# A change to a kernel

A Trainium2 kernel in raw Bass. Each change is traced through the code before it is run; then its result is given, and at the end why.

## The inputs

From the reference program:

~~~python
kernel_name = 'mk_gnn_ffn_d1_gnn_r32_57d9bd'
~~~

The reference program's inputs, by name, type and shape:

~~~text
x: float32 [3125, 256]
src: int32 [53125]
dst: int32 [53125]
edge_type_16: int32 [53125]
edge_weight1: float32 [53125, 1]
L0_gnn_weight: float32 [16, 256, 256]
L0_ffn_Wr: float32 [256, 8]
L0_ffn_br: float32 [8]
L0_ffn_W1: float32 [8, 256, 512]
L0_ffn_b1: float32 [8, 512]
L0_ffn_W2: float32 [8, 512, 256]
L0_ffn_b2: float32 [8, 256]
L0_ffn_gamma: float32 [256]
L0_ffn_beta: float32 [256]
~~~

## The kernel

This version passes the check below. Parts that the changes do not touch are left out, as marked.

~~~python
import numpy as np
import concourse.bass as bass
from concourse import mybir
from contextlib import ExitStack
F32 = mybir.dt.float32
F32R = mybir.dt.float32r
I32 = mybir.dt.int32
U32 = mybir.dt.uint32
ALU = mybir.AluOpType
ACT = mybir.ActivationFunctionType
AX = mybir.AxisListType
P = 128
N_NODES, D = 3125, 256
N_RELS = 16
N_EDGES = 53125
N_EXPERTS, D_FF, TOP_K = 8, 512, 2
LN_EPS = 1e-5
CAPACITY = float(-(-N_NODES * 5 // (4 * N_EXPERTS)))
KH = D // P
NT = -(-N_NODES // P)
LAST = N_NODES - (NT - 1) * P
TROW = N_RELS * D
NCG = TROW // 512
CHUNK = 512
NCH = -(-N_EDGES // CHUNK)
CT = CHUNK // P
TAIL = N_EDGES - (NCH - 1) * CHUNK
SLOTS = 4
WIN = 64
# ... lines 30 to 35 stand in the diff
NQ = TOP_K * NF
NU = NQ // 2
# ... lines 38 to 43 stand in the diff
    table = nc.dram_tensor("table", [NT * P * N_RELS, D], F32, kind="Internal").ap()
    table_tiles = table.rearrange("(t p r) d -> t p (r d)", p=P, r=N_RELS)
    ctx = ExitStack()
    with ctx:
        base = [16512]
        def region(nbytes):
            at = base[0]
# ... lines 51 to 53 left out
        def at(name, shape, dtype, offset):
            return nc.alloc_sbuf_tensor_at(name, shape, dtype, offset=offset)
        def sb(name, shape, dtype=F32):
            return at(name, shape, dtype, region(4 * int(np.prod(shape[1:]))))
        def sem(name):
            return ctx.enter_context(nc.semaphore(name))
        x = sb("x", [P, NT, D])
        acc = sb("acc", [P, KH, ACOLS])
        ident = sb("ident", [P, P])
        minus_half = sb("minus_half", [P, LG])
        eps = sb("eps", [P, LG])
        gamma = sb("gamma", [P, D])
        beta = sb("beta", [P, D])
        wr = sb("wr", [P, KH, N_EXPERTS])
        b1t = sb("b1t", [P, N_EXPERTS * NF])
        b1s = sb("b1s", [P, NQ])
        stat = sb("stat", [P, LG, 6])
# ... lines 71 to 79 stand in the diff
        iota = sb("iota", [P, WIN])
        idx_col = sb("idx_col", [P, NCH, CT], I32)
        norm_col = sb("norm_col", [P, NCH, CT])
        idx_now = sb("idx_now", [P, SLOTS, CT], I32)
        w0_row = sb("w0_row", [1, NCH + 1], I32)
# ... lines 85 to 91 stand in the diff
        r_big = region(65536)
        w_hi = at("w_hi", [P, NCG, KH, 512], F32R, r_big)
        w_lo = at("w_lo", [P, NCG, KH, 512], F32R, r_big + 32768)
        w1_hi = at("w1_hi", [P, TOP_K, KH, D_FF], F32R, r_big)
        w1_lo = at("w1_lo", [P, TOP_K, KH, D_FF], F32R, r_big + 8192)
        w2_hi = at("w2_hi", [P, NQ, D], F32R, r_big + 16384)
# ... lines 98 to 104 stand in the diff
        z = at("z", [P, 2, 2, D], F32, r_cols)
        r_sel = region(4096)
        sel = at("sel", [P, SLOTS, CT, WIN], F32, r_sel)
# ... lines 108 to 110 left out
        t_stage = at("t_stage", [P, 2, TROW], F32, r_stage)
        xl = at("xl", [P, 2 * NG, D], F32, r_stage)
        fb_iota = at("fb_iota", [P, NFB, FBW], F32, r_stage + 1600)
# ... lines 114 to 117 left out
        src_rows = at("src_rows", [NCH, CHUNK], I32, r_gather)
        rel_rows = at("rel_rows", [NCH, CHUNK], I32, r_gather + 2048)
        dst_rows = at("dst_rows", [NCH, CHUNK], I32, r_gather + 4096)
        norm_rows = at("norm_rows", [NCH, CHUNK], F32, r_gather + 6144)
# ... lines 122 to 127 left out
        b1_rows = sb("b1_rows", [N_EXPERTS * NF, P])
        w0_rows = sb("w0_rows", [NCH, 2])
        ones = sb("ones", [P, P])
        mean_sum = sb("mean_sum", [P, KH, NT])
# ... lines 132 to 136 left out
        w_cols = sb("w_cols", [P, TOP_K])
        b2c = sb("b2c", [P, D])
# ... lines 139 to 148 stand in the diff
        pool_step = sem("pool_step")
        consts_ready = sem("consts_ready")
        whi_ready, wlo_even, wlo_odd = sem("whi_ready"), sem("wlo_even"), sem("wlo_odd")
        stat_ready, mv_ready, rstd_ready, xn_ready = sem("stat_ready"), sem("mv_ready"), sem("rstd_ready"), sem("xn_ready")
        tp_ready, hthi_ready, htlo_ready = sem("tp_ready"), sem("hthi_ready"), sem("htlo_ready")
        mm_done, even_out, odd_out = sem("mm_done"), sem("even_out"), sem("odd_out")
        t_written = [sem("t_written0"), sem("t_written1")]
        edge_math, dve_meta, meta_tp, meta_copied = sem("edge_math"), sem("dve_meta"), sem("meta_tp"), sem("meta_copied")
        idx_copied, acc_zeroed = sem("idx_copied"), sem("acc_zeroed")
        idx_now_ready = sem("idx_now_ready")
        gathered = [sem(f"gathered{k}") for k in range(SLOTS)]
        sel_ready, chunk_summed, acc_added = sem("sel_ready"), sem("chunk_summed"), sem("acc_added")
# ... lines 161 to 166 stand in the diff
        mean_ready, logits_ready, route, exp_done = sem("mean_ready"), sem("logits_ready"), sem("route"), sem("exp_done")
        idx_ready = sem("idx_ready")
        w1_got = [sem(f"w1_got{e}") for e in range(TOP_K)]
        w2_got = [sem(f"w2_got{e}") for e in range(TOP_K)]
        b2_got = sem("b2_got")
        wts_ready, wcol_ps, wcol_ready, b2_ps, b2_ready = (
            sem("wts_ready"), sem("wcol_ps"), sem("wcol_ready"), sem("b2_ps"), sem("b2_ready"))
        b1_tp, b1t_ready, b1s_ready = sem("b1_tp"), sem("b1t_ready"), sem("b1s_ready")
# ... lines 175 to 181 left out
        fin_step = sem("fin_step")
        out_written = [sem("out_written0"), sem("out_written1")]
        block = ctx.enter_context(nc.Block())
        def nop_waits(engine):
            engine.nop(nofuse=True)
        def flat(a):
            return a.rearrange("(c e) -> c e", e=CHUNK)
        @block.sync
# ... lines 190 to 201 stand in the diff
            sp.dma_start(x[full:LAST, NT - 1, :], x_in[(NT - 1) * P + full:N_NODES, :]).then_inc(x_in_sem, 16)
            def store_table(t, b):
# ... lines 204 to 213 stand in the diff
                sp.dma_start(w1_raw[:, k, :, :], w1_in.rearrange("e (h p) f -> e p h f", p=P)[e]
                             ).then_inc(w1_got[k], 16)
                sp.dma_start(w2_raw[:, k * NF:(k + 1) * NF, :], w2_in.rearrange("e (j p) d -> e p j d", p=P)[e]
                             ).then_inc(w2_got[k], 16)
                sp.dma_start(b2_pair[0:1, k, :], b2_in[bass.ds(e, 1), :]).then_inc(b2_got, 16)
            def store_out(gi, b, full_group):
                sp.wait_ge(o_ready, gi + 1)
# ... lines 221 to 233 left out
        def _(pool):
            steps = [0]
            def after(ins):
                steps[0] += 1
                ins.then_inc(pool_step, 1)
                pool.wait_ge(pool_step, steps[0])
            nc.gpsimd.memset(x[:, NT - 1, :], 0.0).then_inc(x_zeroed, 1)
            pool.wait_ge(x_zeroed, 1)
            lo = NCH // 32 * 32
# ... lines 243 to 252 left out
            def rstd_pool(var, out_ap, n, half, ready, step_at):
                nc.gpsimd.tensor_tensor(var_eps[:, 0:n], var, eps[:, 0:n], ALU.add).then_inc(pool_step, 1)
                pool.wait_ge(pool_step, step_at)
                nc.gpsimd.tensor_tensor(out_ap, var_eps[:, 0:n], half, ALU.pow).then_inc(ready, 1)
# ... lines 257 to 259 left out
            for c in range(1, NCG, 2):
                pool.wait_ge(w_in_sem[c], 16 * KH)
                pool.wait_ge(whi_ready, c + 1)
                nc.gpsimd.tensor_tensor(w_lo[:, c, :, :], w_raw[:, c, :, :], w_hi[:, c, :, :].bitcast(F32),
                                        ALU.subtract).then_inc(wlo_odd, 1)
            pool.wait_ge(mv_ready, 2)
            pool.wait_ge(rstd_ready, 1)
# ... lines 267 to 272 stand in the diff
            base_steps = steps[0]
            def rstd_tile(t, b):
# ... lines 275 to 283 left out
            nc.gpsimd.memset(acc[:], 0.0).then_inc(acc_zeroed, 1)
            pool.wait_ge(edges_in, 4 * 3 * 16)
            nc.gpsimd.tensor_copy(srcf_rows[:], src_rows[:])
            nc.gpsimd.tensor_copy(relf_rows[:], rel_rows[:])
# ... lines 288 to 294 stand in the diff
                nop_waits(pool)
                for j in range(CT):
# ... lines 297 to 306 left out
            for k in range(SLOTS):
                pool.wait_ge(gathered[k], 64 * (NCH // SLOTS))
            pool.wait_ge(chunk_summed, NCH + SLOTS)
            missed = pool.value_load(w0_row[0:1, NCH:NCH + 1], min_val=0, max_val=1)
            with pool.If(missed):
                with pool.Fori(0, NCH) as c:
                    pool.wait_ge(fb_summed, c * NFB)
                    nc.gpsimd.tensor_copy(idx_now[:, 0, :], idx_col[:, bass.ds(c, 1), :].rearrange("p a b -> p (a b)")
                                          ).then_inc(fb_step, 1)
# ... lines 316 to 340 stand in the diff
                                        ).then_inc(xlb_ready, 1)
            def rstd_out(gi, b, n, step_at):
# ... lines 343 to 345 left out
            def finish(gi, b, n):
# ... lines 347 to 349 left out
                bc = lambda a: a[:].unsqueeze(1).to_broadcast([P, n, D])
                nc.gpsimd.tensor_tensor(ob, zb, bc(gamma), ALU.mult).then_inc(fin_step, 1)
                pool.wait_ge(fin_step, gi * 2 + 1)
# ... lines 353 to 359 stand in the diff
                pool.wait_ge(w2hi_ready, k + 1)
                half = slice(k * NF, k * NF + NF)
                nc.gpsimd.tensor_tensor(w2_lo[:, half, :], w2_raw[:, half, :], w2_hi[:, half, :].bitcast(F32),
                                        ALU.subtract).then_inc(w2lo_ready, 1)
            pool.wait_ge(b2_ready, 1)
            pool.wait_ge(bc_in, 32)
            pool.wait_ge(xl_ready, NT)
            add_b2(0, 2)
            base_steps = steps[0]
# ... lines 369 to 383 left out
            step(12, 0)
            finish(12, 0, 1)
# ... lines 386 to 405 stand in the diff
            def evacuate(t, b, c):
                act.wait_ge(mm_done, t * NCG + (c + 1))
                nc.scalar.activation(t_stage[:, b, c * 512:(c + 1) * 512], bank[c % 4][:], ACT.Copy
                                     ).then_inc(even_out, 1)
            act.wait_ge(w_in_sem[0], 16 * KH)
            nc.scalar.activation(w_hi[:, 0, :, :], w_raw[:, 0, :, :], ACT.Copy).then_inc(whi_ready, 1)
            hi_part(0, 0)
# ... lines 413 to 434 stand in the diff
            act.wait_ge(meta_tp, 1)
            nc.scalar.activation(idx_col[:], tile_cols(5), ACT.Copy).then_inc(idx_copied, 1)
# ... lines 437 to 468 stand in the diff
            act.wait_ge(route, 10)
            nc.scalar.activation(rt[:, 8, :], rt[:, 6, :], ACT.Exp, bias=rt[:, 7, 0:1], accum_out=rt[:, 9, 0:1]
                                 ).then_inc(exp_done, 1)
            act.wait_ge(route, 14)
            nc.scalar.activation(rt[:, 13, 0:TOP_K], rt[:, 11, 0:TOP_K], ACT.Exp, bias=rt[:, 12, 0:1],
                                 accum_out=rt[:, 14, 0:1]).then_inc(exp_done, 1)
            act.wait_ge(idx_ready, 1)
            for k in range(TOP_K):
# ... lines 477 to 483 stand in the diff
            for k in range(TOP_K):
                act.wait_ge(w2s_ready, k + 1)
                half = slice(k * NF, k * NF + NF)
                nc.scalar.activation(w2_hi[:, half, :], w2_raw[:, half, :], ACT.Copy).then_inc(w2hi_ready, 1)
# ... lines 488 to 509 left out
        def _(dve):
# ... lines 511 to 514 left out
            def stats(t, b):
                nc.vector.bn_stats(stat[:, 0, :], x[:, bass.ds(t, 1), :].rearrange("p a d -> p (a d)")
                                   ).then_inc(stat_ready, 1)
                dve.wait_ge(stat_ready, t + 1)
                nop_waits(dve)
                nc.vector.bn_aggr(mv1[:, b, :], stat[:, 0, :]).then_inc(mv_ready, 1)
            def norm(t, b):
                dve.wait_ge(rstd_ready, t + 1)
                dve.wait_ge(tp_ready, t)
                nc.vector.tensor_scalar(xn[:], x[:, bass.ds(t, 1), :].rearrange("p a d -> p (a d)"),
                                        mv1[:, b, 0:1], rstd1[:, bass.ds(t, 1)],
                                        ALU.subtract, ALU.mult).then_inc(xn_ready, 1)
            def lo_part(t, b):
                dve.wait_ge(hthi_ready, t + 1)
                nc.vector.tensor_tensor(ht_lo[:, b, :], bank[4][:, 0:D], ht_hi[:, b, :].bitcast(F32), ALU.subtract
                                        ).then_inc(htlo_ready, 1)
            def evacuate(t, b, c):
                dve.wait_ge(mm_done, t * NCG + (c + 1))
                nc.vector.tensor_copy(t_stage[:, b, c * 512:(c + 1) * 512], bank[c % 4][:]).then_inc(odd_out, 1)
# ... lines 534 to 555 stand in the diff
                evacuate(t, b, 3)
                evacuate(t, b, 5)
# ... lines 558 to 566 stand in the diff
                ins.then_inc(dve_meta, 1)
                dve.wait_ge(dve_meta, meta[0])
            dve.wait_ge(edge_math, 1)
            after(nc.vector.tensor_reduce(w0_rows[:, 0:1], dstf_rows[:], AX.X, ALU.min))
            after(nc.vector.tensor_scalar(pos_rows[:], dstf_rows[:], w0_rows[:, 0:1], None, ALU.subtract))
            after(nc.vector.tensor_scalar(srcf_rows[:], dstf_rows[:], float(NO_NODE // 2), None, ALU.is_lt))
# ... lines 573 to 578 stand in the diff
            dve.wait_ge(meta_tp, 3)
            nc.vector.tensor_copy(rel_pos[:], tile_cols(6)).then_inc(meta_copied, 1)
            dve.wait_ge(meta_tp, 4)
            nc.vector.tensor_copy(dst_col[:], tile_cols(5)).then_inc(meta_copied, 1)
            dve.wait_ge(meta_tp, 5)
            nc.vector.tensor_copy(w0_row[:, 0:NCH], bank[4][0:1, 256:256 + NCH]).then_inc(meta_copied, 1)
            nc.vector.tensor_scalar(w0_row[:, NCH:NCH + 1], bank[4][0:1, 256 + NCH:257 + NCH], 0.5, None, ALU.is_gt
                                    ).then_inc(meta_copied, 1)
# ... lines 587 to 618 stand in the diff
                    dve.wait_ge(fb_added, done)
                    filled += n
                nc.vector.scalar_tensor_tensor(out=fb_norm[:], in0=rel_pos[:], scalar=float(WIN), in1=norm_col[:],
                                               op0=ALU.is_ge, op1=ALU.mult).then_inc(fb_added, 1)
                done += 1
                dve.wait_ge(fb_added, done)
                with dve.Fori(0, NCH) as c:
                    with dve.Fori(0, NFB) as w:
# ... lines 627 to 633 left out
                        for h in range(KH):
                            cols = acc[:, h, bass.ds(w * FBW, FBW)]
# ... lines 636 to 683 stand in the diff
            dve.wait_ge(logits_ready, 1)
            dve.wait_ge(consts_in, 48)
            routed(V.tensor_tensor(rt[:, 0, :], bank[5][0:1, 0:N_EXPERTS], br[:], ALU.add))
# ... lines 687 to 779 left out
            step(12, 0)
            norm_out(12, 0, 1)
# ... lines 782 to 788 stand in the diff
                mm(out_ap, a_lo, b_hi, start=first, stop=False)
                mm(out_ap, a_hi, b_lo, start=False, stop=False)
                return mm(out_ap, a_hi, b_hi, start=False, stop=last)
            def transposes(t, ready, src, bank_ap, done):
                pe.wait_ge(ready, t + 1)
                for h in range(KH):
                    last = nc.tensor.transpose(bank_ap[:, h * P:(h + 1) * P], src[:, h * P:(h + 1) * P], ident[:])
                last.then_inc(done, 1)
            def tile_a(t, b, last=False):
                pe.wait_ge(htlo_ready, t + 1)
                for c in range(NCG):
                    if c == NCG // 2 and not last:
                        transposes(t + 1, xn_ready, xn, bank[4], tp_ready)
                    pe.wait_ge(wlo_even if c % 2 == 0 else wlo_odd, c // 2 + 1)
                    pe.wait_ge(even_out if c % 2 == 0 else odd_out, t * (NCG // 2) + (c // 2 + 1))
                    for kh in range(KH):
                        rows = slice(kh * P, (kh + 1) * P)
                        done = split_product(bank[c % 4][:], ht_hi[:, b, rows], ht_lo[:, b, rows],
                                             w_hi[:, c, kh, :], w_lo[:, c, kh, :], kh == 0, kh == KH - 1)
                    done.then_inc(mm_done, 1)
# ... lines 809 to 814 left out
            def to_columns(rows, b, done):
                for j in range(CT):
                    last = nc.tensor.transpose(bank[b][:, j * NCH:(j + 1) * NCH], rows[:, j * P:(j + 1) * P],
                                               ident[0:NCH, 0:NCH])
                last.then_inc(done, 1)
# ... lines 820 to 826 stand in the diff
            pe.wait_ge(consts_ready, 1)
            mm(bank[4][0:1, 256:256 + NCH], w0_rows[:, 0:1], ident[0:NCH, 0:NCH], start=True, stop=True)
            mm(bank[4][0:1, 256 + NCH:257 + NCH], w0_rows[:, 1:2], ones[0:NCH, 0:1], start=True, stop=True
               ).then_inc(meta_tp, 1)
            pe.wait_ge(meta_copied, 5)
# ... lines 832 to 839 stand in the diff
                    for h in range(KH):
                        for j in range(CT):
# ... lines 842 to 849 stand in the diff
                        pe.wait_ge(fb_gathered, c * 64 + 64)
                        pe.wait_ge(fb_sel_ready, c * NFB + w + 1)
                        for h in range(KH):
                            for j in range(CT):
# ... lines 854 to 875 stand in the diff
                last = mm(bank[5][0:1, 0:N_EXPERTS], mean[:, h:h + 1], wr[:, h, :], start=h == 0, stop=h == KH - 1)
            last.then_inc(logits_ready, 1)
            pe.wait_ge(wts_ready, TOP_K)
            mm(bank[5][:, 16:16 + TOP_K], ones[0:1, :], rt[:, 15, 0:TOP_K], start=True, stop=True).then_inc(wcol_ps, 1)
# ... lines 880 to 897 left out
            def ffn2(gi, b, n):
                pe.wait_ge(glo_ready, gi * NU + (NU + 2))
                for s in range(n):
                    pe.wait_ge(z_ready, gi * 2 + (s + 1))
                    for q in range(NQ):
                        rows = slice(s * P, (s + 1) * P)
# ... lines 904 to 933 left out
~~~

## The check

Each version is built for the chip and then run in the instruction-level simulator with its race detector on. The run must end, and the outputs must be finite and agree with the reference within bounds. A version can fail by a data race, a semaphore race, a deadlock, NaN or inf, wrong values, a read of memory that it has not written, or a refusal by the build. The simulator fills memory that was never written with NaN and refuses most reads of bytes that still belong to an earlier tile. The race detector takes semaphore waits and drains, with what follows from them, as order. Queue order serves between TensorE's matmuls and transposes, except in the row-tile case below; on another engine it does not order a compute instruction's write after an earlier compute instruction's read, whatever the distance. It also counts as data races, when nothing orders them, two engines on one PSUM bank and 32-partition quadrant, reads included; two matmuls from different row tiles of one tiling mode into one bank and quadrant; and two Pool instructions in which different Q7 cores both read or both write the same 16 partitions, the cores being counted from each operand's start partition. A wait on an engine's compute instruction covers its earlier compute instructions. Most reads of SBUF or PSUM bytes last written under another tensor's name are refused, padding included.

## Change 1, to the kernel above

~~~diff
--- before.py
+++ after.py
@@ -30,6 +30,8 @@
 NO_NODE = 1 << 20
 FBW = 400
 NFB = -(-NT * P // FBW)
+NIT = NCH // SLOTS
+LAG = 3
 TG = 2 * P
 NG = -(-NT * P // TG)
 NF = D_FF // P
@@ -38,6 +40,7 @@
 ACOLS = NG * TG
 LG = 5
 NLG = NT // LG
+NEWTON = 11
 assert NT % 2 == 1 and NT == NLG * LG and NCH % SLOTS == 0 and NG == 13
 def gnn_ffn(nc, x_in, src_in, dst_in, rel_in, norm_in, w_in, wr_in, br_in, w1_in, b1_in, w2_in, b2_in,
             gamma_in, beta_in, out):
@@ -71,9 +74,10 @@
         mv1 = sb("mv1", [P, 2, 2])
         var_eps = sb("var_eps", [P, LG])
         rstd1 = sb("rstd1", [P, NT])
-        mv2 = sb("mv2", [P, NT, 2])
-        rstd2 = sb("rstd2", [P, NT])
-        mv2_now = sb("mv2_now", [P, LG, 2])
+        mv2 = sb("mv2", [P, 2])
+        root = sb("root", [P, 3])
+        thr_i = sb("thr_i", [NCH, 2], I32)
+        thr = sb("thr", [NCH, 2])
         mv3 = sb("mv3", [P, 2, 2, 2])
         rstd3 = sb("rstd3", [P, 2 * NG])
         iota_i = sb("iota_i", [P, WIN], I32)
@@ -85,7 +89,7 @@
         xn = sb("xn", [P, D])
         ht_hi = sb("ht_hi", [P, 2, D], F32R)
         ht_lo = sb("ht_lo", [P, 2, D], F32R)
-        acc_stage = sb("acc_stage", [P, 3, D])
+        acc_stage = sb("acc_stage", [P, D])
         xs_hi = sb("xs_hi", [P, 2, KH, TG], F32R)
         xs_lo = sb("xs_lo", [P, 2, KH, TG], F32R)
         g = sb("g", [P, 2, 2, TG])
@@ -98,7 +102,6 @@
         w2_lo = at("w2_lo", [P, NQ, D], F32R, r_big + 24576)
         g_hi = at("g_hi", [P, 2, NQ, TG], F32R, r_big + 32768)
         g_lo = at("g_lo", [P, 2, NQ, TG], F32R, r_big + 49152)
-        xn_group = at("xn_group", [P, LG, D], F32, r_big)
         r_cols = region(4096)
         rel_pos = at("rel_pos", [P, NCH, CT], F32, r_cols)
         dst_col = at("dst_col", [P, NCH, CT], F32, r_cols + 1664)
@@ -139,10 +142,8 @@
         br = sb("br", [1, N_EXPERTS])
         pos_rows = at("pos_rows", [NCH, CHUNK], F32, r_gather + 2048)
         miss_rows = at("miss_rows", [NCH, CHUNK], F32, r_gather)
-        RING = [0, 1, 0, 1, 2]
         bank = [ctx.enter_context(nc.psum_tensor(f"bank{i}", [P, 512], F32)) for i in range(8)]
-        ACC_BANKS, XL_BANKS = [bank[0], bank[1], bank[5]], [bank[2], bank[3], bank[6]]
-        x0_in, x_in_sem, edges_in, consts_in = sem("x0_in"), sem("x_in"), sem("edges_in"), sem("consts_in")
+        x0_in, x12_in, x_in_sem, edges_in, consts_in = sem("x0_in"), sem("x12_in"), sem("x_in"), sem("edges_in"), sem("consts_in")
         bc_in = sem("bc_in")
         w_in_sem = [sem(f"w_in{c}") for c in range(NCG)]
         x_zeroed, rows_filled, ident_ready = sem("x_zeroed"), sem("rows_filled"), sem("ident_ready")
@@ -161,6 +162,8 @@
         fb_step, fb_sel_ready, fb_summed, fb_added, fb_gathered = (
             sem("fb_step"), sem("fb_sel_ready"), sem("fb_summed"), sem("fb_added"), sem("fb_gathered"))
         acc_final = sem("acc_final")
+        newton = sem("newton")
+        xn2_ready = sem("xn2_ready")
         staged, acc_tp, x1_ready = sem("staged"), sem("acc_tp"), sem("x1_ready")
         stat2_ready, mv2_ready, rstd2_ready = sem("stat2_ready"), sem("mv2_ready"), sem("rstd2_ready")
         xng_ready, xl_tp, xlt_ready, xl_ready = sem("xng_ready"), sem("xl_tp"), sem("xlt_ready"), sem("xl_ready")
@@ -190,12 +193,15 @@
         def _(sp):
             sp.dma_start(x[:, 0, :], x_in[0:P, :]).then_inc(x0_in, 16)
             for c in range(NCG):
+                if c == NCG // 2:
+                    sp.dma_start(x[:, 1:3, :], x_in[P:3 * P, :].rearrange("(t p) d -> p t d", p=P)).then_inc(x12_in, 16)
                 for kh in range(KH):
                     sp.dma_start(w_raw[:, c, kh, :].rearrange("p (r o) -> p r o", r=2),
                                  w_in[2 * c:2 * c + 2, kh * P:(kh + 1) * P, :].rearrange("r p o -> p r o")
                                  ).then_inc(w_in_sem[c], 16)
-            sp.dma_start(x[:, 1:NT - 1, :],
-                         x_in[P:(NT - 1) * P, :].rearrange("(t p) d -> p t d", p=P)).then_inc(x_in_sem, 16)
+            sp.wait_ge(w_in_sem[NCG - 1], 16 * KH)
+            sp.dma_start(x[:, 3:NT - 1, :],
+                         x_in[3 * P:(NT - 1) * P, :].rearrange("(t p) d -> p t d", p=P)).then_inc(x_in_sem, 16)
             sp.wait_ge(x_zeroed, 1)
             full = LAST // 16 * 16
             sp.dma_start(x[0:full, NT - 1, :], x_in[(NT - 1) * P:(NT - 1) * P + full, :]).then_inc(x_in_sem, 16)
@@ -204,10 +210,16 @@
                 sp.wait_ge(even_out, NCG // 2 * (t + 1) + 2)
                 sp.wait_ge(odd_out, NCG // 2 * (t + 1) + 2)
                 sp.dma_start(table_tiles[t], t_stage[:, b, :]).then_inc(t_written[b], 16)
+            def store_table_in_parts(t, b):
+                for n in range(NCG // 2):
+                    sp.wait_ge(even_out, NCG // 2 * t + n + 3)
+                    sp.wait_ge(odd_out, NCG // 2 * t + n + 3)
+                    part = slice(n * 1024, (n + 1) * 1024)
+                    sp.dma_start(table_tiles[t][:, part], t_stage[:, b, part]).then_inc(t_written[b], 16)
             with sp.Fori(0, NT // 2) as i:
                 for b in range(2):
                     store_table(2 * i + b, b)
-            store_table(NT - 1, 0)
+            store_table_in_parts(NT - 1, 0)
             sp.wait_ge(idx_ready, 1)
             for k in range(TOP_K):
                 e = sp.value_load(top_i[0:1, k:k + 1], min_val=0, max_val=N_EXPERTS - 1)
@@ -267,6 +279,7 @@
             steps[0] += 1
             rstd_pool(mv1[:, 1, 1:2], rstd1[:, 1:2], 1, minus_half[:, 0:1], rstd_ready, steps[0])
             nc.gpsimd.memset(ones[:], 1.0)
+            nc.gpsimd.iota(thr_i[:, 0:1], [[0, 1]], base=0, channel_multiplier=1)
             nc.gpsimd.iota(iota_i[:], [[1, WIN]], base=0, channel_multiplier=0).then_inc(consts_ready, 1)
             pool.wait_ge(consts_ready, 1)
             nc.gpsimd.tensor_copy(iota[:], iota_i[:]).then_inc(consts_ready, 1)
@@ -288,7 +301,7 @@
             after(nc.gpsimd.tensor_copy(dstf_rows[:], dst_rows[:]))
             after(nc.gpsimd.tensor_scalar(idxf_rows[:], srcf_rows[:], float(N_RELS), 0.0, ALU.mult, ALU.add))
             nc.gpsimd.tensor_tensor(idxf_rows[:], idxf_rows[:], relf_rows[:], ALU.add).then_inc(edge_math, 1)
-            pool.wait_ge(t_written[0], 16 * (NT // 2 + 1))
+            pool.wait_ge(t_written[0], 16 * (NT // 2 + NCG // 2))
             pool.wait_ge(t_written[1], 16 * (NT // 2))
             pool.wait_ge(meta_tp, 4)
             def gather(slot, signal):
@@ -316,25 +329,6 @@
                     pool.wait_ge(fb_step, c + 1)
                     gather(0, fb_gathered)
                     pool.wait_ge(fb_gathered, c * 64 + 64)
-            base_steps = steps[0]
-            def rstd_group(gi):
-                pool.wait_ge(mv2_ready, gi + 1)
-                pool.wait_ge(rstd2_ready, gi)
-                rstd_pool(mv2[:, bass.ds(gi * LG, LG), 1], rstd2[:, bass.ds(gi * LG, LG)], LG, minus_half[:],
-                          rstd2_ready, gi + (base_steps + 1))
-            def keep_xl(gi):
-                for j in range(LG):
-                    pool.wait_ge(xng_ready, gi * LG + j + 1)
-                    last = nc.gpsimd.tensor_copy(xl[:, bass.ds(gi * LG + j, 1), :].rearrange("p a b -> p (a b)"),
-                                                 xn_group[:, j, :])
-                    last.then_inc(xl_ready, 1)
-            pool.wait_ge(acc_final, 1)
-            rstd_group(0)
-            with pool.Fori(0, NLG - 1) as gi:
-                rstd_group(gi + 1)
-                keep_xl(gi)
-            keep_xl(NLG - 1)
-            steps[0] = base_steps + NLG
             def add_b2(gi, n):
                 cols = xl[:, bass.ds(gi * 2, n), :]
                 nc.gpsimd.tensor_tensor(cols, cols, b2c[:].unsqueeze(1).to_broadcast([P, n, D]), ALU.add
@@ -353,7 +347,7 @@
                 nc.gpsimd.tensor_tensor(ob, ob, bc(beta), ALU.add).then_inc(fin_step, 1)
                 pool.wait_ge(fin_step, gi * 2 + 2)
                 nc.gpsimd.tensor_tensor(ob, ob, x[:, bass.ds(gi * 2, n), :], ALU.add).then_inc(o_ready, 1)
-            pool.wait_ge(xlt_ready, KH * (NT + 2))
+            pool.wait_ge(xlt_ready, KH * NT)
             nc.gpsimd.tensor_copy(xs_hi[:, 0, :, :], acc[:, :, 0:TG]).then_inc(xshi_ready, 1)
             nc.gpsimd.tensor_copy(xs_hi[:, 1, :, :], acc[:, :, TG:2 * TG]).then_inc(xshi_ready, 1)
             for k in range(TOP_K):
@@ -386,20 +380,7 @@
         @block.scalar
         def _(act):
             act.sem_inc(even_out, 2)
-            act.sem_inc(xlt_ready, 2 * KH)
             act.sem_inc(gelu_done, NU)
-            act.wait_ge(rows_filled, 4)
-            for rows, src in ((src_rows, src_in), (rel_rows, rel_in), (dst_rows, dst_in),
-                              (norm_rows, norm_in.rearrange("e one -> (e one)"))):
-                lo, full = NCH // 32 * 32, NCH - 1
-                act.dma_start(rows[0:lo, :], flat(src[0:lo * CHUNK])).then_inc(edges_in, 16)
-                act.dma_start(rows[lo:full, :], flat(src[lo * CHUNK:full * CHUNK])).then_inc(edges_in, 16)
-                act.dma_start(rows[full:NCH, 0:TAIL], src[full * CHUNK:N_EDGES].unsqueeze(0)).then_inc(edges_in, 16)
-            act.dma_start(b1_rows[:], b1_in.rearrange("e (j p) -> (e j) p", p=P)).then_inc(consts_in, 16)
-            act.dma_start(wr[:], wr_in.rearrange("(h p) e -> p h e", p=P)).then_inc(consts_in, 16)
-            act.dma_start(br[:], br_in.unsqueeze(0)).then_inc(consts_in, 16)
-            act.dma_start(gamma[:], gamma_in.unsqueeze(0).to_broadcast([P, D])).then_inc(bc_in, 16)
-            act.dma_start(beta[:], beta_in.unsqueeze(0).to_broadcast([P, D])).then_inc(bc_in, 16)
             def hi_part(t, b):
                 act.wait_ge(tp_ready, t + 1)
                 nc.scalar.activation(ht_hi[:, b, :], bank[4][:, 0:D], ACT.Copy).then_inc(hthi_ready, 1)
@@ -413,22 +394,34 @@
             for c in range(1, NCG):
                 act.wait_ge(w_in_sem[c], 16 * KH)
                 nc.scalar.activation(w_hi[:, c, :, :], w_raw[:, c, :, :], ACT.Copy).then_inc(whi_ready, 1)
-            act.wait_ge(wlo_even, NCG // 2)
-            act.wait_ge(wlo_odd, NCG // 2)
+                if c in (3, 5, 7):
+                    evacuate(0, 0, c - 3)
+            hi_part(1, 1)
+            evacuate(0, 0, 6)
+            act.wait_ge(rows_filled, 4)
+            for rows, src in ((src_rows, src_in), (rel_rows, rel_in), (dst_rows, dst_in),
+                              (norm_rows, norm_in.rearrange("e one -> (e one)"))):
+                lo, full = NCH // 32 * 32, NCH - 1
+                act.dma_start(rows[0:lo, :], flat(src[0:lo * CHUNK])).then_inc(edges_in, 16)
+                act.dma_start(rows[lo:full, :], flat(src[lo * CHUNK:full * CHUNK])).then_inc(edges_in, 16)
+                act.dma_start(rows[full:NCH, 0:TAIL], src[full * CHUNK:N_EDGES].unsqueeze(0)).then_inc(edges_in, 16)
+            act.dma_start(b1_rows[:], b1_in.rearrange("e (j p) -> (e j) p", p=P)).then_inc(consts_in, 16)
+            act.dma_start(wr[:], wr_in.rearrange("(h p) e -> p h e", p=P)).then_inc(consts_in, 16)
+            act.dma_start(br[:], br_in.unsqueeze(0)).then_inc(consts_in, 16)
+            act.dma_start(gamma[:], gamma_in.unsqueeze(0).to_broadcast([P, D])).then_inc(bc_in, 16)
+            act.dma_start(beta[:], beta_in.unsqueeze(0).to_broadcast([P, D])).then_inc(bc_in, 16)
             def tile_a(t, b, last=False):
-                if isinstance(t, int):
-                    act.wait_ge(t_written[b], 16 * (t // 2))
-                else:
-                    act.wait_ge(t_written[b], t * 8 - 8 * b)
+                act.wait_ge(t_written[b], t * 8 - 8 * b)
                 evacuate(t, b, 0)
                 evacuate(t, b, 2)
                 if not last:
                     hi_part(t + 1, 1 - b)
                 evacuate(t, b, 4)
                 evacuate(t, b, 6)
-            with act.Fori(0, NT // 2) as i:
-                for b in range(2):
-                    tile_a(2 * i + b, b)
+            with act.Fori(0, (NT - 3) // 2) as i:
+                tile_a(2 * i + 1, 1)
+                tile_a(2 * i + 2, 0)
+            tile_a(NT - 2, 1)
             tile_a(NT - 1, 0, last=True)
             def tile_cols(b):
                 return bank[b][:, 0:CT * NCH].rearrange("p (j c) -> p c j", j=CT)
@@ -437,32 +430,46 @@
             act.wait_ge(meta_tp, 2)
             nc.scalar.activation(norm_col[:], tile_cols(7), ACT.Copy).then_inc(meta_copied, 1)
             act.wait_ge(idx_copied, 1)
-            with act.Fori(0, NCH // SLOTS) as i:
+            def place_indices(i):
                 for k in range(SLOTS):
                     act.wait_ge(gathered[k], i * 64)
                     nc.scalar.activation(idx_now[:, k, :], idx_col[:, bass.ds(i * SLOTS + k, 1), :].rearrange(
                         "p a b -> p (a b)"), ACT.Copy).then_inc(idx_now_ready, 1)
+            def stage(t):
+                act.wait_ge(acc_tp, t)
+                nc.scalar.activation(acc_stage[:].rearrange("p (h n) -> p h n", h=KH),
+                                     acc[:, :, bass.ds(t * P, P)], ACT.Copy).then_inc(staged, 1)
+            def keep(t):
+                act.wait_ge(xn2_ready, t + 1)
+                nc.scalar.activation(xl[:, bass.ds(t, 1), :].rearrange("p a d -> p (a d)"), xn[:], ACT.Copy
+                                     ).then_inc(xl_ready, 1)
+                act.wait_ge(xl_tp, t + 1)
+                for h in range(KH):
+                    nc.scalar.activation(acc[:, h, bass.ds(t * P, P)], bank[3][:, h * P:(h + 1) * P], ACT.Copy,
+                                         accum_out=mean_sum[:, h, bass.ds(t, 1)]).then_inc(xlt_ready, 1)
+            act.wait_ge(meta_copied, 5)
+            general = act.value_load(w0_row[0:1, NCH:NCH + 1], min_val=0, max_val=1)
+            with act.If(general):
+                with act.Fori(0, NIT) as i:
+                    place_indices(i)
+                act.wait_ge(acc_final, 1)
+                with act.Fori(0, NT) as t:
+                    stage(t)
+                    keep(t)
+            with act.Else():
+                with act.Fori(0, LAG) as i:
+                    place_indices(i)
+                with act.Fori(0, NIT - LAG) as t:
+                    place_indices(t + LAG)
+                    act.wait_ge(acc_added, t * SLOTS + (LAG * SLOTS + 2))
+                    stage(t)
+                    keep(t)
+                act.wait_ge(acc_added, NCH + 2)
+                for t in range(NIT - LAG, NT):
+                    stage(t)
+                    keep(t)
             act.wait_ge(b1_tp, 1)
             nc.scalar.activation(b1t[:], bank[4][:, 0:N_EXPERTS * NF], ACT.Copy).then_inc(b1t_ready, 1)
-            def stage(t, s):
-                act.wait_ge(acc_tp, t + 1)
-                nc.scalar.activation(acc_stage[:, s, :].rearrange("p (h n) -> p h n", h=KH),
-                                     acc[:, :, bass.ds(t * P, P)], ACT.Copy).then_inc(staged, 1)
-            def transposed(t, j):
-                act.wait_ge(xl_tp, t + 1)
-                for h in range(KH):
-                    nc.scalar.activation(acc[:, h, bass.ds(t * P, P)], XL_BANKS[RING[j]][:, h * P:(h + 1) * P], ACT.Copy,
-                                         accum_out=mean_sum[:, h, bass.ds(t, 1)]).then_inc(xlt_ready, 1)
-            act.wait_ge(acc_final, 1)
-            for j in range(LG):
-                stage(j, RING[j])
-            with act.Fori(0, NLG - 1) as gi:
-                for j in range(LG):
-                    stage(gi * LG + (LG + j), RING[j])
-                for j in range(LG):
-                    transposed(gi * LG + j, j)
-            for j in range(LG):
-                transposed((NLG - 1) * LG + j, j)
             act.wait_ge(route, 3)
             nc.scalar.activation(rt[:, 2, :], rt[:, 0, :], ACT.Exp, bias=rt[:, 1, 0:1], accum_out=rt[:, 3, 0:1]
                                  ).then_inc(exp_done, 1)
@@ -477,7 +484,6 @@
                 e = act.value_load(top_i[0:1, k:k + 1], min_val=0, max_val=N_EXPERTS - 1)
                 nc.scalar.activation(b1s[:, k * NF:(k + 1) * NF], b1t[:, bass.ds(e * NF, NF)], ACT.Copy
                                      ).then_inc(b1s_ready, 1)
-            act.wait_ge(xl_ready, NT)
             for k in range(TOP_K):
                 act.wait_ge(w1_got[k], 16)
                 nc.scalar.activation(w1_hi[:, k, :, :], w1_raw[:, k, :, :], ACT.Copy).then_inc(w1hi_ready, 1)
@@ -534,22 +540,29 @@
             dve.wait_ge(x0_in, 16)
             stats(0, 0)
             norm(0, 0)
-            for n, c in enumerate(range(0, NCG, 2)):
+            def w_low(c):
                 dve.wait_ge(w_in_sem[c], 16 * KH)
                 dve.wait_ge(whi_ready, c + 1)
                 nc.vector.tensor_tensor(w_lo[:, c, :, :], w_raw[:, c, :, :], w_hi[:, c, :, :].bitcast(F32),
                                         ALU.subtract).then_inc(wlo_even, 1)
-                if n == 0:
-                    lo_part(0, 0)
+            w_low(0)
+            lo_part(0, 0)
+            w_low(2)
+            w_low(4)
+            evacuate(0, 0, 1)
+            w_low(6)
+            dve.wait_ge(x12_in, 16)
+            stats(1, 1)
+            evacuate(0, 0, 3)
+            norm(1, 1)
+            evacuate(0, 0, 5)
+            lo_part(1, 1)
+            evacuate(0, 0, 7)
             dve.wait_ge(x_in_sem, 48)
-            dve.wait_ge(wlo_odd, NCG // 2)
             def tile_a(t, b, last=False):
                 if not last:
                     stats(t + 1, 1 - b)
-                if isinstance(t, int):
-                    dve.wait_ge(t_written[b], 16 * (t // 2))
-                else:
-                    dve.wait_ge(t_written[b], t * 8 - 8 * b)
+                dve.wait_ge(t_written[b], t * 8 - 8 * b)
                 evacuate(t, b, 1)
                 if not last:
                     norm(t + 1, 1 - b)
@@ -558,9 +571,10 @@
                 if not last:
                     lo_part(t + 1, 1 - b)
                 evacuate(t, b, 7)
-            with dve.Fori(0, NT // 2) as i:
-                for b in range(2):
-                    tile_a(2 * i + b, b)
+            with dve.Fori(0, (NT - 3) // 2) as i:
+                tile_a(2 * i + 1, 1)
+                tile_a(2 * i + 2, 0)
+            tile_a(NT - 2, 1)
             meta = [0]
             def after(ins):
                 meta[0] += 1
@@ -573,6 +587,13 @@
             after(nc.vector.scalar_tensor_tensor(out=miss_rows[:], in0=pos_rows[:], scalar=float(WIN),
                                                  in1=srcf_rows[:], op0=ALU.is_ge, op1=ALU.mult))
             after(nc.vector.tensor_reduce(w0_rows[:, 1:2], miss_rows[:], AX.X, ALU.max))
+            dve.wait_ge(consts_ready, 1)
+            after(nc.vector.tensor_scalar(thr_i[:, 1:2], thr_i[:, 0:1], SLOTS.bit_length() - 1, None,
+                                          ALU.arith_shift_right))
+            after(nc.vector.tensor_scalar(thr[:, 0:1], thr_i[:, 1:2], float(P), float(P * (1 - LAG)), ALU.mult,
+                                          ALU.add))
+            after(nc.vector.tensor_tensor(thr[:, 1:2], w0_rows[:, 0:1], thr[:, 0:1], ALU.is_lt))
+            after(nc.vector.tensor_tensor(w0_rows[:, 1:2], w0_rows[:, 1:2], thr[:, 1:2], ALU.max))
             tile_a(NT - 1, 0, last=True)
             def tile_cols(b):
                 return bank[b][:, 0:CT * NCH].rearrange("p (j c) -> p c j", j=CT)
@@ -587,32 +608,66 @@
             dve.wait_ge(meta_copied, 5)
             dve.wait_ge(consts_ready, 2)
             dve.wait_ge(acc_zeroed, 1)
-            with dve.Fori(0, NCH // SLOTS) as i:
+            def weigh(i):
                 for k in range(SLOTS):
                     c = bass.ds(i * SLOTS + k, 1)
                     for j in range(CT):
                         last = nc.vector.tensor_scalar(sel[:, k, j, :], iota[:], rel_pos[:, c, j], norm_col[:, c, j],
                                                        ALU.is_equal, ALU.mult)
                     last.then_inc(sel_ready, 1)
+            def add_chunk(i, k):
+                w0 = dve.value_load(w0_row[0:1, bass.ds(i * SLOTS + k, 1)], min_val=0, max_val=N_NODES - 1)
+                dve.wait_ge(chunk_summed, i * SLOTS + (SLOTS + k + 1))
+                dve.wait_ge(acc_added, i * SLOTS + (k + 2))
+                window = acc[:, :, bass.ds(w0, WIN)]
+                nc.vector.tensor_tensor(window, window, bank[6 + k % 2][:, 0:KH * WIN].rearrange(
+                    "p (h w) -> p h w", h=KH), ALU.add).then_inc(acc_added, 1)
+            def chunks(i):
+                weigh(i)
                 for k in range(SLOTS):
-                    w0 = dve.value_load(w0_row[0:1, bass.ds(i * SLOTS + k, 1)], min_val=0, max_val=N_NODES - 1)
-                    dve.wait_ge(chunk_summed, i * SLOTS + (SLOTS + k + 1))
-                    dve.wait_ge(acc_added, i * SLOTS + (k + 2))
-                    window = acc[:, :, bass.ds(w0, WIN)]
-                    nc.vector.tensor_tensor(window, window, bank[6 + k % 2][:, 0:KH * WIN].rearrange(
-                        "p (h w) -> p h w", h=KH), ALU.add).then_inc(acc_added, 1)
-            dve.wait_ge(acc_added, NCH + 2)
-            missed = dve.value_load(w0_row[0:1, NCH:NCH + 1], min_val=0, max_val=1)
-            with dve.If(missed):
-                dve.wait_ge(t_written[0], 16 * (NT // 2 + 1))
+                    add_chunk(i, k)
+            def add_messages(t):
+                dve.wait_ge(acc_tp, t + 1)
+                tile = x[:, bass.ds(t, 1), :].rearrange("p a d -> p (a d)")
+                nc.vector.tensor_tensor(tile, tile, bank[5][:, 0:D], ALU.add).then_inc(x1_ready, 1)
+                dve.wait_ge(x1_ready, t + 1)
+                nop_waits(dve)
+                nc.vector.bn_stats(stat[:, 0, :], tile).then_inc(stat2_ready, 1)
+                dve.wait_ge(stat2_ready, t * 2 + 1)
+                nop_waits(dve)
+                nc.vector.bn_aggr(mv2[:], stat[:, 0, :]).then_inc(stat2_ready, 1)
+            def normalise(t):
+                dve.wait_ge(stat2_ready, t * 2 + 2)
+                n = [0]
+                def then(ins):
+                    n[0] += 1
+                    ins.then_inc(newton, 1)
+                    dve.wait_ge(newton, t * NEWTON + n[0])
+                ve, y, m = root[:, 0:1], root[:, 1:2], root[:, 2:3]
+                then(nc.vector.tensor_scalar(ve, mv2[:, 1:2], LN_EPS, None, ALU.add))
+                then(nc.vector.tensor_scalar(y.bitcast(I32), ve.bitcast(I32), -0.5, 1597463007.0, ALU.mult, ALU.add))
+                for _ in range(3):
+                    then(nc.vector.tensor_tensor(m, y, y, ALU.mult))
+                    then(nc.vector.scalar_tensor_tensor(out=m, in0=m, scalar=-0.5, in1=ve, op0=ALU.mult, op1=ALU.mult))
+                    then(nc.vector.scalar_tensor_tensor(out=y, in0=m, scalar=1.5, in1=y, op0=ALU.add, op1=ALU.mult))
+                assert n[0] == NEWTON
+                dve.wait_ge(xl_tp, t)
+                dve.wait_ge(xl_ready, t)
+                nc.vector.tensor_scalar(xn[:], x[:, bass.ds(t, 1), :].rearrange("p a d -> p (a d)"),
+                                        mv2[:, 0:1], y, ALU.subtract, ALU.mult).then_inc(xn2_ready, 1)
+            general = dve.value_load(w0_row[0:1, NCH:NCH + 1], min_val=0, max_val=1)
+            with dve.If(general):
+                with dve.Fori(0, NIT) as i:
+                    chunks(i)
+                dve.wait_ge(acc_added, NCH + 2)
+                dve.wait_ge(t_written[0], 16 * (NT // 2 + NCG // 2))
                 dve.wait_ge(t_written[1], 16 * (NT // 2))
-                nc.vector.tensor_copy(fb_iota[:, 0, 0:WIN], iota[:]).then_inc(fb_added, 1)
-                done = 1
+                line = fb_iota[:].rearrange("p a b -> p (a b)")
+                nc.vector.tensor_copy(line[:, 0:WIN], iota[:]).then_inc(fb_added, 1)
+                done, filled = 1, WIN
                 dve.wait_ge(fb_added, done)
-                filled = WIN
                 while filled < NFB * FBW:
                     n = min(filled, NFB * FBW - filled)
-                    line = fb_iota[:].rearrange("p a b -> p (a b)")
                     nc.vector.tensor_scalar(line[:, filled:filled + n], line[:, 0:n], float(filled), None, ALU.add
                                             ).then_inc(fb_added, 1)
                     done += 1
@@ -636,48 +691,30 @@
                             nc.vector.tensor_tensor(cols, cols, bank[6 + h][:, 0:FBW], ALU.add
                                                     ).then_inc(fb_added, 1)
                         dve.wait_ge(fb_added, s * KH + (done + KH))
-            dve.drain().then_inc(acc_final, 1)
-            def add_messages(t, j):
-                dve.wait_ge(acc_tp, t + 1 + 2)
-                tile = x[:, bass.ds(t, 1), :].rearrange("p a d -> p (a d)")
-                nc.vector.tensor_tensor(tile, tile, ACC_BANKS[RING[j]][:, 0:D], ALU.add).then_inc(x1_ready, 1)
-                dve.wait_ge(x1_ready, t + 1)
-                nop_waits(dve)
-                nc.vector.bn_stats(stat[:, j, :], tile).then_inc(stat2_ready, 1)
-            def aggregate(gi):
-                dve.wait_ge(stat2_ready, gi * (2 * LG) + LG)
-                nop_waits(dve)
-                for j in range(LG):
-                    nc.vector.bn_aggr(mv2_now[:, j, :], stat[:, j, :]).then_inc(stat2_ready, 1)
-                dve.wait_ge(stat2_ready, gi * (2 * LG) + 2 * LG)
-                nc.vector.tensor_copy(mv2[:, bass.ds(gi * LG, LG), :], mv2_now[:]).then_inc(mv2_ready, 1)
-            def normalise(gi):
-                dve.wait_ge(rstd2_ready, gi + 1)
-                for j in range(LG):
-                    t = gi * LG + j
-                    nc.vector.tensor_scalar(xn_group[:, j, :], x[:, bass.ds(t, 1), :].rearrange("p a d -> p (a d)"),
-                                            mv2[:, bass.ds(t, 1), 0], rstd2[:, bass.ds(t, 1)],
-                                            ALU.subtract, ALU.mult).then_inc(xng_ready, 1)
-            def normalise_loop(gi):
-                dve.wait_ge(xl_ready, gi * LG)
-                dve.wait_ge(xl_tp, gi * LG)
-                normalise(gi)
-            for j in range(LG):
-                add_messages(j, j)
-            aggregate(0)
-            with dve.Fori(0, NLG - 1) as gi:
-                for j in range(LG):
-                    add_messages(gi * LG + (LG + j), j)
-                aggregate(gi + 1)
-                normalise_loop(gi)
-            normalise_loop(NLG - 1)
+                dve.drain().then_inc(acc_final, 1)
+                with dve.Fori(0, NT) as t:
+                    add_messages(t)
+                    normalise(t)
+            with dve.Else():
+                with dve.Fori(0, LAG) as i:
+                    chunks(i)
+                with dve.Fori(0, NIT - LAG) as t:
+                    weigh(t + LAG)
+                    add_messages(t)
+                    add_chunk(t + LAG, 0)
+                    normalise(t)
+                    for k in range(1, SLOTS):
+                        add_chunk(t + LAG, k)
+                for t in range(NIT - LAG, NT):
+                    add_messages(t)
+                    normalise(t)
             n_route = [0]
             def routed(ins):
                 n_route[0] += 1
                 ins.then_inc(route, 1)
                 dve.wait_ge(route, n_route[0])
             V = nc.vector
-            dve.wait_ge(xlt_ready, KH * (NT + 2))
+            dve.wait_ge(xlt_ready, KH * NT)
             V.tensor_reduce(mean[:], mean_sum[:], AX.X, ALU.add).then_inc(mean_ready, 1)
             dve.wait_ge(mean_ready, 1)
             V.tensor_scalar(mean[:], mean[:], 1.0 / N_NODES, None, ALU.mult).then_inc(mean_ready, 1)
@@ -782,7 +819,6 @@
         @block.tensor
         def _(pe):
             pe.sem_inc(chunk_summed, SLOTS)
-            pe.sem_inc(acc_tp, 2)
             pe.sem_inc(ffn2_done, 2)
             mm = nc.tensor.matmul
             def split_product(out_ap, a_hi, a_lo, b_hi, b_lo, first, last):
@@ -820,7 +856,7 @@
             pe.wait_ge(edge_math, 1)
             to_columns(idxf_rows, 5, meta_tp)
             to_columns(norm_rows, 7, meta_tp)
-            pe.wait_ge(dve_meta, 5)
+            pe.wait_ge(dve_meta, 9)
             to_columns(pos_rows, 6, meta_tp)
             pe.wait_ge(idx_copied, 1)
             to_columns(dstf_rows, 5, meta_tp)
@@ -832,8 +868,8 @@
             pe.wait_ge(consts_in, 48)
             nc.tensor.transpose(bank[4][:, 0:N_EXPERTS * NF], b1_rows[:],
                                 ident[0:N_EXPERTS * NF, 0:N_EXPERTS * NF]).then_inc(b1_tp, 1)
-            with pe.Fori(0, NCH // SLOTS) as i:
-                for k in range(SLOTS):
+            def sum_chunks(i, ks):
+                for k in ks:
                     pe.wait_ge(sel_ready, i * SLOTS + (k + 1))
                     pe.wait_ge(acc_added, i * SLOTS + (k + 1))
                     pe.wait_ge(gathered[k], i * 64 + 64)
@@ -842,8 +878,16 @@
                             last = mm(bank[6 + k % 2][:, h * WIN:(h + 1) * WIN], gath[:, k, j, h * P:(h + 1) * P],
                                       sel[:, k, j, :], start=j == 0, stop=j == CT - 1)
                     last.then_inc(chunk_summed, 1)
-            missed = pe.value_load(w0_row[0:1, NCH:NCH + 1], min_val=0, max_val=1)
-            with pe.If(missed):
+            def acc_tile(t):
+                pe.wait_ge(x1_ready, t)
+                transposes(t, staged, acc_stage, bank[5], acc_tp)
+            def xl_tile(t):
+                pe.wait_ge(xlt_ready, t * KH)
+                transposes(t, xn2_ready, xn, bank[3], xl_tp)
+            general = pe.value_load(w0_row[0:1, NCH:NCH + 1], min_val=0, max_val=1)
+            with pe.If(general):
+                with pe.Fori(0, NIT) as i:
+                    sum_chunks(i, range(SLOTS))
                 pe.wait_ge(acc_added, NCH + 2)
                 with pe.Fori(0, NCH) as c:
                     with pe.Fori(0, NFB) as w:
@@ -854,22 +898,22 @@
                                 last = mm(bank[6 + h][:, 0:FBW], gath[:, 0, j, h * P:(h + 1) * P], fb_sel[:, j, :],
                                           start=j == 0, stop=j == CT - 1)
                         last.then_inc(fb_summed, 1)
-            def acc_tile(t, j):
-                if not isinstance(t, int) or t >= 2:
-                    pe.wait_ge(x1_ready, t - 1)
-                transposes(t, staged, acc_stage[:, RING[j], :], ACC_BANKS[RING[j]], acc_tp)
-            def xl_tile(t, j):
-                pe.wait_ge(xlt_ready, t * KH + KH)
-                transposes(t, xng_ready, xn_group[:, j, :], XL_BANKS[RING[j]], xl_tp)
-            for j in range(LG):
-                acc_tile(j, j)
-            with pe.Fori(0, NLG - 1) as gi:
-                for j in range(LG):
-                    acc_tile(gi * LG + (LG + j), j)
-                for j in range(LG):
-                    xl_tile(gi * LG + j, j)
-            for j in range(LG):
-                xl_tile((NLG - 1) * LG + j, j)
+                with pe.Fori(0, NT) as t:
+                    acc_tile(t)
+                    xl_tile(t)
+            with pe.Else():
+                with pe.Fori(0, LAG) as i:
+                    sum_chunks(i, range(SLOTS))
+                with pe.Fori(0, NIT - LAG) as t:
+                    sum_chunks(t + LAG, (0,))
+                    acc_tile(t)
+                    sum_chunks(t + LAG, (1,))
+                    sum_chunks(t + LAG, (2,))
+                    xl_tile(t)
+                    sum_chunks(t + LAG, (3,))
+                for t in range(NIT - LAG, NT):
+                    acc_tile(t)
+                    xl_tile(t)
             pe.wait_ge(mean_ready, 2)
             pe.wait_ge(b1t_ready, 1)
             for h in range(KH):
~~~

### Trace

1. The hunks in order:
 - Constants NIT=26, LAG=3 and NEWTON=11.
 - `mv2` and `acc_stage` shrink; `root`, `thr_i` and `thr` appear; `xn_group`, RING and the bank lists go; new semaphores x12_in, newton and xn2_ready.
 - SP: x tiles 1-2 load early, and the last table tile is stored in four parts.
 - Pool: an iota into `thr_i`, a new `t_written[0]` total, `rstd_group`/`keep_xl` removed, and `xlt_ready` without its offset.
 - ACT: edge DMAs move later, tile 0 evacuation interleaves with the weight split, and `place_indices`, `stage` and `keep` sit under If/Else.
 - DVE: the same tile 0 interleave, four more meta steps, and the chunk loop merged with `add_messages` and a Newton `normalise`.
 - PE: `dve_meta` 9, `sum_chunks`, `acc_tile` (bank 5) and `xl_tile` (bank 3).

2. Tile 0: can the interleave deadlock? ACT does whi 0, `hi_part(0,0)`, whi 1-3, then evacuates c=0 on mm_done≥1. PE needs wlo_even≥1 and htlo≥1, and DVE gives both first. ACT evacuates c=2 on mm_done≥3; this needs `w_low(2)`, which needs whi≥3, present. ACT evacuates c=4 on mm_done≥5. PE first transposes tile 1, which needs xn_ready≥2 from `norm(1,1)`. DVE reaches it after `w_low(6)` (whi≥7, issued before that evacuation) and after evacuating c=3. Pool's rstd 1 follows its wlo_odd loop, needing whi≥8, also issued earlier. PE c=6 needs even_out≥4: the initial 2 plus c=0 and c=2. The chain ends.

3. The waits on wlo_even and wlo_odd are removed. Does `t_stage` share bytes with `w_raw`? That placement line is left out. Both are 32768 bytes. With the same base, evacuation c of buffer 0 hits w_raw chunk c//2. mm_done≥c+1 implies that PE waited for wlo of every chunk up to c, hence its readers finished. Buffer 1 hits chunks 4-7 only after mm_done≥9. No printed line shows a different overlap.

4. Tile loop: i=0 gives t=1,2; i=10 gives 21,22; then 23 and 24. Waits t*8-8b: t=1 gives 0, t=2 gives 16, t=23 gives 176 (eleven odd tiles), t=24 gives 192 (twelve even tiles). These match the stores.

5. Parts of tile 24: `even_out` is 2+96 before it, and part n needs 99+n, exactly chunk 2n; `odd_out` is alike. t_written[0] ends at 16*(12+4)=256, matching Pool's and DVE's `NT // 2 + NCG // 2`. Could a part meet the wait for 192? Part 0 needs both engines to have evacuated once, and each did so after its own wait for 192. Closed.

6. x tiles: `dve.wait_ge(x12_in, 16)` precedes `stats(1,1)`. The three later loads give x_in_sem 48 before tile 3 is read. Reuse of `stat` by `stats(1,1)` is ordered through mv_ready, Pool and rstd_ready, awaited in `norm(0,0)`.

7. Thresholds: the iota into `thr_i` comes before the consts_ready increment on Pool, and DVE waits for it. SLOTS.bit_length()-1 is 2, so group i=c>>2; thr = 128*i - 256. The immediate shift and the int32-to-fp32 conversion are Vector operations with small exact values. Meta count 5+4=9 equals PE's 9. The flag becomes 1 if w0 < 128*(i-2).

8. Can a later chunk touch tile t while ACT stages or rewrites it? `stage(t)` in the merged loop waits acc_added≥4t+14; less the offset of 2, groups 0..t+2 are added. A remaining group i≥t+3 has w0≥128*(t+1) in the Else path, and its window runs upward only. t=0: groups 0-2 are in, the rest start at 128 or above. t=22: groups to 24 are in, group 25 starts at 2944=23*128 or above. The tail waits NCH+2. So the addresses are disjoint. With sorted edges at 17 per node, group 25 starts near node 3012, above 2944, so Else is the likely branch; the other branch completes all sums and `acc_final` first.

9. Merged loop for deadlock, trip t=0: ACT places indices of group 3 before its acc_added wait of 14, which groups 0-2 meet. PE sums chunk 12 (acc_added≥13), then `acc_tile(0)` on staged≥1. DVE `add_messages(0)` gets acc_tp≥1, adds chunk 12 (now 15), normalises. PE sums 13 (≥14), sums 14 (≥15), does `xl_tile(0)` on xn2_ready≥1, then sums 15 (≥16), after DVE added 13. ACT `keep(0)` gets xl_tp≥1. A middle trip t=10 has the same gaps: stage 54, chunk sums 53, 54, 55, 56. At t=22 ACT waits 102 after placing group 25; then tiles 23 and 24 follow without chunks.

10. Buffer reuse: `acc_stage` is rewritten after acc_tp≥t; bank 5 after x1_ready≥t; bank 3 after xlt_ready≥2t; `xn` after xl_tp≥t and xl_ready≥t. Is rewriting `mv2` and `root` ordered after the last read of them on DVE? For `mv2` and `root` that read raises xn2_ready. PE waits for it in `xl_tile(t-1)`, and DVE then waits for chunk 3's sum or `acc_tile(t)`, both issued later on PE. The PSUM page of the Trainium skill says matmuls complete in program order. Closed, tail and general loop included.

11. ACT rewriting acc after its own staging read goes through staged, acc_tp, DVE and xn2_ready. `xl` over `t_stage`: ACT waited on gathered≥64, and Pool gathers only after both t_written totals. Old bank 3 and bank 5 readers precede signals that PE waits for.

12. Newton: 2+9=11 steps, waits t*11+n. The magic constant rounds to a multiple of 128 in fp32, which is harmless: the Vector page of the Trainium skill says integers are exact only below 2^24, and the seed needs a few digits. The result near 0x5f37xxxx fits int32, and three iterations bring the error to about fp32 level. Padded rows give (0-0)*finite=0; var+eps=1e-5 stays positive.

13. Consumers: xlt_ready totals 50, matching Pool and DVE; xl_ready totals 25, now from ACT, and Pool still waits for NT before `add_b2`. Removing ACT's wait goes with `xn_group` leaving r_big; w_hi's readers ended long before. `steps[0]` loses NLG along with the five removed Pool increments. `b1t` is read later from bank 4, which nothing rewrites before b1t_ready.

14. No fault follows from the printed lines. The riskiest new access is DVE adding into `acc` while ACT stages and rewrites tile t; it is closed by `thr` together with `act.wait_ge(acc_added, t * SLOTS + (LAG * SLOTS + 2))`. What remains open is the hidden placement of `w_raw` and the builder's handling of the new branches. The forecast is a pass.

Verdict before the run: it passes the check (chance of passing: 80 in 100).

### Result

The version passed the check.

## Why change 1 passed

A near version failed with a semaphore race:

~~~text
SemaphoreRace: SP (I-138) increments semaphore 100:x0_in from 16 to 32 and is not ordered after DVE (I-1313)'s wait for it >= 16, which can be met by SP (I-129) (incremented it to 16) and also by this update: on hardware the wait may pass after either.
~~~

From that version to this one:

~~~diff
--- before.py
+++ after.py
@@ -144,5 +144,5 @@
         miss_rows = at("miss_rows", [NCH, CHUNK], F32, r_gather)
         bank = [ctx.enter_context(nc.psum_tensor(f"bank{i}", [P, 512], F32)) for i in range(8)]
-        x0_in, x_in_sem, edges_in, consts_in = sem("x0_in"), sem("x_in"), sem("edges_in"), sem("consts_in")
+        x0_in, x12_in, x_in_sem, edges_in, consts_in = sem("x0_in"), sem("x12_in"), sem("x_in"), sem("edges_in"), sem("consts_in")
         bc_in = sem("bc_in")
         w_in_sem = [sem(f"w_in{c}") for c in range(NCG)]
@@ -163,5 +163,5 @@
             sem("fb_step"), sem("fb_sel_ready"), sem("fb_summed"), sem("fb_added"), sem("fb_gathered"))
         acc_final = sem("acc_final")
-        newton, xl_read = sem("newton"), sem("xl_read")
+        newton = sem("newton")
         xn2_ready = sem("xn2_ready")
         staged, acc_tp, x1_ready = sem("staged"), sem("acc_tp"), sem("x1_ready")
@@ -195,5 +195,5 @@
             for c in range(NCG):
                 if c == NCG // 2:
-                    sp.dma_start(x[:, 1:3, :], x_in[P:3 * P, :].rearrange("(t p) d -> p t d", p=P)).then_inc(x0_in, 16)
+                    sp.dma_start(x[:, 1:3, :], x_in[P:3 * P, :].rearrange("(t p) d -> p t d", p=P)).then_inc(x12_in, 16)
                 for kh in range(KH):
                     sp.dma_start(w_raw[:, c, kh, :].rearrange("p (r o) -> p r o", r=2),
@@ -552,5 +552,5 @@
             evacuate(0, 0, 1)
             w_low(6)
-            dve.wait_ge(x0_in, 32)
+            dve.wait_ge(x12_in, 16)
             stats(1, 1)
             evacuate(0, 0, 3)
@@ -820,5 +820,4 @@
         def _(pe):
             pe.sem_inc(chunk_summed, SLOTS)
-            pe.sem_inc(acc_tp, 2)
             pe.sem_inc(ffn2_done, 2)
             mm = nc.tensor.matmul
~~~

The place where this could most easily have broken is the early load of x tiles 1 and 2. SP issues it halfway through the weight loads, and nothing orders it after DVE's first wait, `dve.wait_ge(x0_in, 16)`, or after the tile 0 load's increments. The near version sent its completion to the same semaphore, with `.then_inc(x0_in, 16)`, and later waited `dve.wait_ge(x0_in, 32)`. The message names that pair: SP (I-138) raises `x0_in` from 16 to 32 unordered with DVE (I-1313)'s wait for 16, which I-129 or this update can meet.

The message supplies the deciding rule for the simulator: an increment that can also meet a wait must be ordered after it or after the increments that the wait counted. The Trainium skill's DMA page gives the same hazard for the chip. A DMA's 16 increments come from engines that finish independently, so two DMAs in flight on one semaphore can fill a count before the first has fully landed. `stats(0, 0)` could then read part of tile 0 stale (not run on a chip).

Here the load has its own semaphore, `x12_in`, raised once by 16. `dve.wait_ge(x12_in, 16)` stands before `stats(1, 1)`, so only the tile 0 load can meet the `x0_in` wait.

The merged loop also holds. `stage(t)` waits for groups 0 to t+2. Under the `thr` test, later chunks start at column 128*(t+1) or above, outside tile t.

The trace in hindsight. The forecast was right. Step 8, which bounds later windows by `thr`, and steps 9 and 10, which recount the merged loop and its buffer reuse, carried it. Step 6 found the `x12_in` wait ahead of `stats(1,1)` but did not say that a shared `x0_in` would have raced, so the near fault was only partly covered.

Step 12 is false at "The result near 0x5f37xxxx": that is the added constant. The seed's bits are the constant minus half of the input's bits, about 0x3f7759df (before fp32 rounding) for a variance near 1. It still fits int32.

Step 3 rested on the left-out placement of `w_raw`, and the choice of branch in step 8 assumed sorted edges. The pass settles for the simulator the doubts about placement and about how the builder handles the new branches.

To carry over. When a change splits or advances a DMA load, check that its completion does not raise a semaphore on which an earlier load's wait is still unordered with it, unless it is ordered after the increments that the wait counted. A higher threshold for the second wait does not protect the first.
